# Piecewise interleaving of the high and low expert weight halves in the DRAM split table, with one store per piece and re-indexed expert matmuls

A Trainium2 kernel in raw Bass, reviewed for correctness before it was run.

## The reference

~~~python
import numpy as np
import jax
import jax.numpy as jnp
def _softmax(x, axis=-1):
    return jax.nn.softmax(x, axis=axis)
def _gelu(x):
    return jax.nn.gelu(x, approximate=True)
def _silu(x):
    return jax.nn.silu(x)
def _sigmoid(x):
    return jax.nn.sigmoid(x)
def _layernorm(x, axis=-1, eps=1e-05):
    m = jnp.mean(x, axis=axis, keepdims=True)
    v = jnp.var(x, axis=axis, keepdims=True)
    return (x - m) / jnp.sqrt(v + eps)
def _scatter_add(tgt, idx, src, axis=0):
    return tgt.at[idx].add(src)
def _segment_sum(src, seg, n):
    return jax.ops.segment_sum(src, seg, n)
kernel_name = 'mk_gps_d1_gnn_r32_1caf4e'
def setup_inputs(seed: int=0):
    np.random.seed(seed)
    _w = jnp.asarray
    def _rec_inputs():
        import jax
        import jax.numpy as jnp
        _gk = jax.random.key(seed)
        x = -0.0003713 + 1 * jax.random.normal(jax.random.fold_in(_gk, 1), (3125, 256), jnp.float32)
        src = jax.random.randint(jax.random.fold_in(_gk, 2), (50000,), 0, 3125, jnp.int32)
        dst = jnp.minimum((3125 * jax.random.uniform(jax.random.fold_in(_gk, 3), (50000,)) ** 2.0).astype(jnp.int32), 99999)
        _o = jnp.argsort(dst, stable=True)
        src = src[_o]
        dst = dst[_o]
        edge_attr_128 = -5.16925e-05 + 1.00005 * jax.random.normal(jax.random.fold_in(_gk, 11), (50000, 128), jnp.float32)
        return (x, src, dst, edge_attr_128)
    x, src, dst, edge_attr_128 = _rec_inputs()
    def _L0_gnn_setup():
        import jax, jax.numpy as jnp
        import numpy as np
        N_NODES = 50000
        N_EDGES = 25000
        IN_DIM = 256
        OUT_DIM = 256
        EDGE_DIM = 128
        BN_EPS = 1e-05
        key = jax.random.key(seed)
        ks = jax.random.split(key, 10)
        s = lambda d: 1.0 / np.sqrt(d)
        return {'x': jax.random.normal(ks[0], (N_NODES, IN_DIM), dtype=jnp.float32), 'edge_index': jax.random.randint(ks[1], (2, N_EDGES), 0, N_NODES, dtype=jnp.int64), 'edge_attr': jax.random.normal(ks[2], (N_EDGES, EDGE_DIM), dtype=jnp.float32), 'W_edge': jax.random.uniform(ks[3], (EDGE_DIM, IN_DIM), jnp.float32, -s(EDGE_DIM), s(EDGE_DIM)), 'b_edge': jnp.zeros((IN_DIM,), jnp.float32), 'W1': jax.random.uniform(ks[4], (IN_DIM, OUT_DIM), jnp.float32, -s(IN_DIM), s(IN_DIM)), 'b1': jnp.zeros((OUT_DIM,), jnp.float32), 'W2': jax.random.uniform(ks[5], (OUT_DIM, OUT_DIM), jnp.float32, -s(OUT_DIM), s(OUT_DIM)), 'b2': jnp.zeros((OUT_DIM,), jnp.float32), 'eps': jnp.float32(0.0), 'gamma': jnp.ones((OUT_DIM,), jnp.float32), 'beta': jnp.zeros((OUT_DIM,), jnp.float32)}
    _L0_gnn_all = _L0_gnn_setup()
    _L0_gnn_in = {k: v for k, v in _L0_gnn_all.items() if k in ('W_edge', 'b_edge', 'W1', 'b1', 'W2', 'b2', 'eps', 'gamma', 'beta')}
    del _L0_gnn_all
    def _L0_mix_setup():
        import jax, jax.numpy as jnp
        import numpy as np
        NUM_HEADS = 8
        key = jax.random.key(seed)
        ks = jax.random.split(key, 5)
        B, N, C = (8, 512, 256)
        x = jax.random.normal(ks[0], (B, N, C), dtype=jnp.float32)
        Wq = jax.random.normal(ks[1], (C, C), dtype=jnp.float32) * 0.02
        Wkv = jax.random.normal(ks[2], (2 * C, C), dtype=jnp.float32) * 0.02
        Wproj = jax.random.normal(ks[3], (C, C), dtype=jnp.float32) * 0.02
        bproj = jnp.zeros((C,), dtype=jnp.float32)
        return {'x': x, 'Wq': Wq, 'Wkv': Wkv, 'Wproj': Wproj, 'bproj': bproj}
    _L0_mix_all = _L0_mix_setup()
    _L0_mix_in = {k: v for k, v in _L0_mix_all.items() if k in ('Wq', 'Wkv', 'Wproj', 'bproj')}
    del _L0_mix_all
    def _L0_ffn_setup():
        import jax, jax.numpy as jnp
        import numpy as np
        TOP_K = 2
        LN_EPS = 1e-05
        key = jax.random.key(seed)
        ks = jax.random.split(key, 8)
        B, S, D, E, H = (16, 1024, 256, 8, 1024)
        x = jax.random.normal(ks[0], (B, S, D), dtype=jnp.float32)
        Wr = jax.random.normal(ks[1], (D, E), dtype=jnp.float32) * 0.1
        br = jnp.zeros((E,), dtype=jnp.float32)
        ln_g = jnp.ones((E, D), dtype=jnp.float32)
        ln_b = jnp.zeros((E, D), dtype=jnp.float32)
        W1 = jax.random.normal(ks[2], (E, D, H), dtype=jnp.float32) * (1.0 / np.sqrt(D))
        b1 = jnp.zeros((E, H), dtype=jnp.float32)
        W2 = jax.random.normal(ks[3], (E, H, D), dtype=jnp.float32) * (1.0 / np.sqrt(H))
        b2 = jnp.zeros((E, D), dtype=jnp.float32)
        return {'x': x, 'Wr': Wr, 'br': br, 'ln_g': ln_g, 'ln_b': ln_b, 'W1': W1, 'b1': b1, 'W2': W2, 'b2': b2}
    _L0_ffn_all = _L0_ffn_setup()
    _L0_ffn_in = {k: v for k, v in _L0_ffn_all.items() if k in ('Wr', 'br', 'ln_g', 'ln_b', 'W1', 'b1', 'W2', 'b2')}
    del _L0_ffn_all
    return {'x': x, 'src': src, 'dst': dst, 'edge_attr_128': edge_attr_128, 'L0_gnn_W_edge': _L0_gnn_in['W_edge'], 'L0_gnn_b_edge': _L0_gnn_in['b_edge'], 'L0_gnn_W1': _L0_gnn_in['W1'], 'L0_gnn_b1': _L0_gnn_in['b1'], 'L0_gnn_W2': _L0_gnn_in['W2'], 'L0_gnn_b2': _L0_gnn_in['b2'], 'L0_gnn_eps': _L0_gnn_in['eps'], 'L0_gnn_gamma': _L0_gnn_in['gamma'], 'L0_gnn_beta': _L0_gnn_in['beta'], 'L0_mix_Wq': _L0_mix_in['Wq'], 'L0_mix_Wkv': _L0_mix_in['Wkv'], 'L0_mix_Wproj': _L0_mix_in['Wproj'], 'L0_mix_bproj': _L0_mix_in['bproj'], 'L0_ffn_Wr': _L0_ffn_in['Wr'], 'L0_ffn_br': _L0_ffn_in['br'], 'L0_ffn_ln_g': _L0_ffn_in['ln_g'], 'L0_ffn_ln_b': _L0_ffn_in['ln_b'], 'L0_ffn_W1': _L0_ffn_in['W1'], 'L0_ffn_b1': _L0_ffn_in['b1'], 'L0_ffn_W2': _L0_ffn_in['W2'], 'L0_ffn_b2': _L0_ffn_in['b2']}
def reference(x, src, dst, edge_attr_128, L0_gnn_W_edge, L0_gnn_b_edge, L0_gnn_W1, L0_gnn_b1, L0_gnn_W2, L0_gnn_b2, L0_gnn_eps, L0_gnn_gamma, L0_gnn_beta, L0_mix_Wq, L0_mix_Wkv, L0_mix_Wproj, L0_mix_bproj, L0_ffn_Wr, L0_ffn_br, L0_ffn_ln_g, L0_ffn_ln_b, L0_ffn_W1, L0_ffn_b1, L0_ffn_W2, L0_ffn_b2):
    import jax
    import jax.numpy as jnp
    def _L0_gnn_ref(x, edge_index, edge_attr, W_edge, b_edge, W1, b1, W2, b2, eps, gamma, beta):
        import jax, jax.numpy as jnp
        import numpy as np
        N_NODES = 50000
        N_EDGES = 25000
        IN_DIM = 256
        OUT_DIM = 256
        EDGE_DIM = 128
        BN_EPS = 1e-05
        src, dst = (edge_index[0], edge_index[1])
        e = edge_attr @ W_edge + b_edge
        msg = jax.nn.relu(x[src] + e)
        agg = jax.ops.segment_sum(msg, dst, num_segments=x.shape[0])
        h = (1.0 + eps) * x + agg
        h = jax.nn.relu(h @ W1 + b1) @ W2 + b2
        mean = jnp.mean(h, axis=0)
        var = jnp.var(h, axis=0)
        h = (h - mean) * jax.lax.rsqrt(var + BN_EPS) * gamma + beta
        return jax.nn.relu(h)
    def _L0_mix_ref(x, Wq, Wkv, Wproj, bproj):
        import jax, jax.numpy as jnp
        import numpy as np
        NUM_HEADS = 8
        B, N, C = x.shape
        h = NUM_HEADS
        d = C // h
        q = jnp.einsum('bnc,oc->bno', x, Wq).reshape(B, N, h, d).transpose(0, 2, 1, 3)
        kv = jnp.einsum('bnc,oc->bno', x, Wkv).reshape(B, N, 2, h, d)
        k = kv[:, :, 0].transpose(0, 2, 1, 3)
        v = kv[:, :, 1].transpose(0, 2, 1, 3)
        q = jax.nn.elu(q) + 1.0
        k = jax.nn.elu(k) + 1.0
        k_sum = k.sum(axis=2)
        D_inv = 1.0 / jnp.maximum(jnp.einsum('bhnd,bhd->bhn', q, k_sum), 1e-06)
        context = jnp.einsum('bhnd,bhne->bhde', k, v)
        attn = jnp.einsum('bhnd,bhde->bhne', q, context) * D_inv[..., None]
        out = attn.transpose(0, 2, 1, 3).reshape(B, N, C)
        out = jnp.einsum('bnc,oc->bno', out, Wproj) + bproj
        return out
    def _L0_ffn_ref(x, Wr, br, ln_g, ln_b, W1, b1, W2, b2):
        import jax, jax.numpy as jnp
        import numpy as np
        TOP_K = 2
        LN_EPS = 1e-05
        B, S, D = x.shape
        N = B * S
        xt = x.reshape(N, D)
        logits = xt @ Wr + br
        probs = jax.nn.softmax(logits, axis=-1)
        top_p, top_idx = jax.lax.top_k(probs, TOP_K)
        weights = top_p / top_p.sum(axis=-1, keepdims=True)
        mu = xt.mean(axis=-1, keepdims=True)
        var = ((xt - mu) ** 2).mean(axis=-1, keepdims=True)
        xn = (xt - mu) * jax.lax.rsqrt(var + LN_EPS)
        xe = xn[None, :, :] * ln_g[:, None, :] + ln_b[:, None, :]
        h = jax.nn.gelu(jnp.einsum('end,edh->enh', xe, W1) + b1[:, None, :], approximate=False)
        y = jnp.einsum('enh,ehd->end', h, W2) + b2[:, None, :]
        y_tok = jnp.transpose(y, (1, 0, 2))
        sel = jnp.take_along_axis(y_tok, top_idx[:, :, None], axis=1)
        out = (weights[:, :, None] * sel).sum(axis=1)
        return out.reshape(B, S, D)
    edge_index = jnp.stack([src, dst])
    xn = _layernorm(x, axis=-1)
    x = x + _L0_gnn_ref(xn, edge_index, edge_attr_128, L0_gnn_W_edge, L0_gnn_b_edge, L0_gnn_W1, L0_gnn_b1, L0_gnn_W2, L0_gnn_b2, L0_gnn_eps, L0_gnn_gamma, L0_gnn_beta) + _L0_mix_ref(xn[None], L0_mix_Wq, L0_mix_Wkv, L0_mix_Wproj, L0_mix_bproj)[0]
    x = x + _L0_ffn_ref(_layernorm(x, axis=-1)[None], L0_ffn_Wr, L0_ffn_br, L0_ffn_ln_g, L0_ffn_ln_b, L0_ffn_W1, L0_ffn_b1, L0_ffn_W2, L0_ffn_b2)[0]
    return x
_drawn_inputs = setup_inputs
def setup_inputs(seed=0):
    import zlib
    import numpy as np
    out = dict(_drawn_inputs(seed))
    spreads = {'L0_gnn_b_edge': (0.0, 0.1),
     'L0_gnn_b1': (0.0, 0.337),
     'L0_gnn_b2': (0.0, 0.8),
     'L0_gnn_gamma': (1.0, 0.2),
     'L0_gnn_beta': (0.0, 0.1),
     'L0_mix_bproj': (0.0, 0.1),
     'L0_ffn_br': (0.0, 0.1),
     'L0_ffn_ln_g': (1.0, 0.2),
     'L0_ffn_ln_b': (0.0, 0.1),
     'L0_ffn_b1': (0.0, 0.1),
     'L0_ffn_b2': (0.0, 0.1)}
    factors = {'L0_mix_Wq': 8.0, 'L0_mix_Wkv': 5.633, 'L0_mix_Wproj': 5.581}
    for name, (base, spread) in spreads.items():
        noise = np.random.default_rng([zlib.crc32(name.encode()), seed]).standard_normal(out[name].shape)
        drawn = base * np.exp(spread * noise) if base else spread * noise
        out[name] = jnp.asarray(drawn.astype(out[name].dtype))
    for name, factor in factors.items():
        out[name] = (out[name] * factor).astype(out[name].dtype)
    return out
~~~

## The kernel before

This version passed the check below.

Parts that the change does not touch are left out, as marked.

~~~python
import concourse.bass as bass
from concourse import mybir
from contextlib import ExitStack
F32 = mybir.dt.float32
F32R = mybir.dt.float32r
I32 = mybir.dt.int32
ALU = mybir.AluOpType
ACT = mybir.ActivationFunctionType
AX = mybir.AxisListType
PE = mybir.EngineType.PE
DVE = mybir.EngineType.DVE
ACT_ENGINE = mybir.EngineType.Activation
POOL = mybir.EngineType.Pool
P = 128
NODES, DIM = 3125, 256
EDGES, EDGE_DIM = 50000, 128
EXPERTS, HIDDEN = 8, 1024
HEAD_DIM = 32
HALVES = DIM // P
TILE = 125
TILES = NODES // TILE
CHUNK_TILES = 5
CHUNKS = TILES // CHUNK_TILES
GT = 6
GROUP = GT * P
GROUPS = -(-EDGES // GROUP)
TAIL = EDGES - (GROUPS - 1) * GROUP
PAIRS = GT // 2
PIECES = 4
DEN0 = 2 * TILES + 1
NB = 2
WINDOW = P
WINDOWS = -(-NODES // WINDOW)
COLS = 448
COL_CHUNKS = -(-NODES // COLS)
NODES_PAD = COLS * COL_CHUNKS
H_COLS = NODES_PAD + WINDOW
SLOTS = (2 * NODES + EXPERTS * (P - 1)) // P
LIST = P // 2
MAIN = SLOTS - 4
TOKS = 4
YS = 4
W_COLS = HALVES * HIDDEN + HIDDEN // P * DIM
W_PIECE = 512
RAWS = 3
STORE_LAG = 6
W_PIECES = W_COLS // W_PIECE
SPLITS = EXPERTS * W_PIECES
CONST_DMAS = 10
WEIGHT_DMAS = 7
SPLIT = 3
XROWS = 2 * CHUNKS * EXPERTS
STAGES = 4
LEAD = ((0,), (1, 2), (3, 4))
FAR = 8192
LN_EPS = 1e-5
DMA_ROWS = 112
assert TAIL <= P and GROUPS % 2 == 0 and SLOTS <= LIST and YS == TOKS and MAIN % TOKS == 0 and MAIN % 2 == 0 and CHUNKS % 2 == 1 and 2 * (TILES + COL_CHUNKS) + 2 == GROUPS == SPLITS + 2
class Chain:
    def __init__(self, eng, sem, base=0):
# ... lines 61 to 65 left out
def build(nc, a, out):
    with ExitStack() as ctx:
        def sb(name, shape, dt=F32):
            return ctx.enter_context(nc.sbuf_tensor(name, shape, dt))
        def sem(name):
            return ctx.enter_context(nc.semaphore(name))
        node_table = nc.dram_tensor("node_table", [NODES, DIM], F32).ap()
        token_table = nc.dram_tensor("token_table", [NODES, DIM], F32).ap()
        split_table = nc.dram_tensor("split_table", [EXPERTS, P, 2 * W_COLS], F32).ap()
# ... lines 75 to 81 left out
        work = sb("work", [P, 9216])
        wts_offset = next_offset()
        wts = sb("wts", [P, 10752])
        def view(t, lo, *dims):
            n = 1
            for d in dims:
                n *= d
            v = t[:, lo:lo + n]
            if len(dims) == 2:
                v = v.rearrange("p (a b) -> p a b", b=dims[1])
            if len(dims) == 3:
                v = v.rearrange("p (a b c) -> p a b c", b=dims[1], c=dims[2])
            return v
        ea = view(work, 0, 2, GT, EDGE_DIM)
        xg_work = view(work, 1536, 2, GT, DIM)
        xg = [xg_work[:, 0], xg_work[:, 1]]
        msg = view(work, 4608, 2, GT, DIM)
        onehot = view(work, 7680, 2, GT, P)
        table_stage = view(work, 1536, STAGES * CHUNK_TILES, DIM).rearrange("p (u t) d -> p u t d", u=STAGES)
        w_natural = view(work, 7168, 8, DIM)
        z1 = view(work, 0, 2, HALVES, COLS)
        y_cur = [view(work, o, HALVES, CHUNK_TILES * TILE) for o in (0, 1250, 5120, 6370, 7620)]
        ob = view(work, 6400, 2, 2 * CHUNK_TILES, P)
        oa = view(work, 0, 2, 2 * CHUNK_TILES, P)
        rt = view(work, 0, 6, TILES, EXPERTS)
        oh = work[:, 5120:5120 + 4 * CHUNK_TILES * LIST].rearrange("p (u s t c) -> p u s t c", u=2, s=2, t=CHUNK_TILES)
        tok = view(work, 0, TOKS, DIM)
        xeT = view(work, 1024, 2, HALVES, P)
        hid = view(work, 1536, 2, HIDDEN)
        ys = view(work, 3584, YS, DIM)
        raw = [wts[:, u * W_PIECE:(u + 1) * W_PIECE] for u in range(RAWS)]
        raw_hi = [nc.alloc_sbuf_tensor_at(f"raw_hi{u}", [P, W_PIECE], F32R, offset=wts_offset + 4 * (RAWS + u) * W_PIECE)
                  for u in range(RAWS)]
        raw_lo = [nc.alloc_sbuf_tensor_at(f"raw_lo{u}", [P, W_PIECE], F32R, offset=wts_offset + 4 * (2 * RAWS + u) * W_PIECE)
                  for u in range(RAWS)]
        bias = view(wts, 5376, 2, HIDDEN + DIM)
        wsplit = nc.alloc_sbuf_tensor_at("wsplit", [P, 2, 2 * W_COLS], F32R, offset=hT_offset)
        xeT_hi = nc.alloc_sbuf_tensor_at("xeT_hi", [P, 2, HALVES, P], F32R, offset=work_offset + 4 * 5120)
        xeT_lo = nc.alloc_sbuf_tensor_at("xeT_lo", [P, 2, HALVES, P], F32R, offset=work_offset + 4 * 5632)
        hidT_hi = nc.alloc_sbuf_tensor_at("hidT_hi", [P, HIDDEN // P, P], F32R, offset=work_offset + 4 * 6144)
        hidT_lo = nc.alloc_sbuf_tensor_at("hidT_lo", [P, HIDDEN // P, P], F32R, offset=work_offset + 4 * 7168)
        h_hi = nc.alloc_sbuf_tensor_at("h_hi", [P, 2, HALVES, COLS], F32R, offset=work_offset + 4 * 1792)
        h_lo = nc.alloc_sbuf_tensor_at("h_lo", [P, 2, HALVES, COLS], F32R, offset=work_offset + 4 * 3584)
        z_hi = nc.alloc_sbuf_tensor_at("z_hi", [P, 2, HALVES, COLS], F32R, offset=work_offset + 4 * 5376)
        z_lo = nc.alloc_sbuf_tensor_at("z_lo", [P, 2, HALVES, COLS], F32R, offset=work_offset + 4 * 7168)
        early = wts[:, 5376:]
        dst_i = early[0:GROUPS, 0:GROUP].bitcast(I32)
        dst_f = early[0:GROUPS, 768:768 + GROUP]
        rel = early[0:GROUPS, 1536:1536 + GROUP]
        src_i = early[0:GROUPS, 2304:2304 + GROUP].bitcast(I32)
        src_f = early[0:GROUPS, 3072:3072 + GROUP]
        span = early[0:GROUPS, 3840:3840 + GROUP]
        qn = view(early, 2304, HALVES, COLS)
        dinv = view(early, 3200, 2, HALVES, COLS)
        relT = sb("relT", [P, GROUPS, GT])
        srcT = sb("srcT", [P, GROUPS, GT], I32)
        idx_cur = sb("idx_cur", [P, GT], I32)
        base_row = sb("base_row", [1, P], I32)
        miss_i = sb("miss_i", [1, 1], I32)
        gstat = sb("gstat", [GROUPS, 4])
        w_edge = sb("w_edge", [P, DIM])
        eaT = sb("eaT", [P, 2, GT, P])
        w1 = sb("w1", [P, HALVES, DIM])
# ... lines 145 to 148 left out
        w2_hi = sb("w2_hi", [P, HALVES, DIM], F32R)
        w2_lo = nc.alloc_sbuf_tensor_at("w2_lo", [P, HALVES, DIM], F32R, offset=w2_offset)
        wqT = sb("wqT", [P, HALVES, DIM])
        wkvT = sb("wkvT", [P, HALVES, 2 * DIM])
# ... lines 153 to 205 left out
        banks = ctx.enter_context(nc.psum_tensor("banks", [P, 8 * 512], F32))
# ... lines 207 to 312 left out
        lists_ready = sem("lists_ready")
        raw_in = [sem(f"raw_in{u}") for u in range(RAWS)]
        raw_high = sem("raw_high")
        raw_low = sem("raw_low")
        split_stored = [sem(f"split_stored{u}") for u in range(RAWS)]
        w_in = [sem(f"w_in{u}") for u in range(2)]
        bias_in = [sem(f"bias_in{u}") for u in range(2)]
# ... lines 320 to 340 left out
        def experts_of(engine, j, n):
            return nc.values_load_multi_w_load_instructions(ej_i[0:1, bass.ds(j + 3, n)], engines=(engine,), min_val=0,
                                                            max_val=EXPERTS - 1)[1]
        def by_fives(nodes, c):
# ... lines 345 to 350 left out
        def load_edges(sp, g, n, u, fresh):
            if not fresh:
                sp.wait_ge(eaT_ps, n - 1)
            rows = a["edge_attr_128"][bass.ds(g * GROUP, GROUP), :].rearrange("(p j) d -> p (j d)", j=GT)
            sp.dma_start(ea[:, u].rearrange("p j d -> p (j d)"), rows).then_inc(ea_in[u], 16)
        def load_tail(sp, n, u):
# ... lines 357 to 415 left out
        def mark_window(dve, g, u):
            nc.vector.tensor_tensor(onehot[:, u], iota_f[:].unsqueeze(1).to_broadcast([P, GT, P]),
                                    relT[:, bass.ds(g, 1)].rearrange("p a j -> p (a j)").unsqueeze(2).to_broadcast([P, GT, P]),
                                    ALU.is_equal).then_inc(onehot_ready, 1)
        def mark_from_psum(dve, g, u):
# ... lines 421 to 437 left out
        def add_window(dve, n, start, mixed, fresh=False):
            dve.wait_ge(agg_ready, n + 1)
            if not fresh:
                dve.wait_ge(agg_read, n)
            dve.wait_ge(mx_h, mixed)
            w = hT[:, :, bass.ds(start, WINDOW)]
            nc.vector.tensor_tensor(w, bank[5][:, 0:DIM].rearrange("p (h c) -> p h c", h=HALVES),
                                    w, ALU.add).then_inc(agg_read, 1)
        def mixed_by(n):
            return min(TILES, n // 2 + 1)
        def rounds_of(b):
            return len(range(b, GROUPS, NB))
        def raw_piece(i):
            e, q = i // W_PIECES, i % W_PIECES
            first = HALVES * HIDDEN // W_PIECE
            if q < first:
                k, c = q * W_PIECE // HIDDEN, q * W_PIECE % HIDDEN
                return a["L0_ffn_W1"][e][k * P:(k + 1) * P, c:c + W_PIECE], raw[i % RAWS]
            rows = W_PIECE // DIM * P
            return (a["L0_ffn_W2"][e][(q - first) * rows:(q - first + 1) * rows, :].rearrange("(c p) d -> p c d", p=P),
                    raw[i % RAWS].rearrange("p (c d) -> p c d", d=DIM))
        def load_raw(sp, i):
            if i >= RAWS:
                sp.wait_ge(raw_low, i - RAWS + 1)
            d, s = raw_piece(i)
            sp.dma_start(s, d).then_inc(raw_in[i % RAWS], 16)
        def store_split(sp, i):
            e, lo = i // W_PIECES, i % W_PIECES * W_PIECE
            sp.wait_ge(raw_low, i + 1)
            sp.dma_start(split_table[e, :, lo:lo + W_PIECE], raw_hi[i % RAWS][:].bitcast(F32)).then_inc(split_stored[i % RAWS], 16)
            sp.dma_start(split_table[e, :, W_COLS + lo:W_COLS + lo + W_PIECE], raw_lo[i % RAWS][:].bitcast(F32)).then_inc(split_stored[i % RAWS], 16)
        def round_high(act, i):
            act.wait_ge(raw_in[i % RAWS], 16 * (i // RAWS + 1))
            if i >= RAWS:
                act.wait_ge(split_stored[i % RAWS], 32 * (i // RAWS))
            nc.scalar.copy(raw_hi[i % RAWS][:], raw[i % RAWS]).then_inc(raw_high, 1)
        def round_low(dve, i):
            dve.wait_ge(raw_high, i + 1)
            if i >= RAWS:
                dve.wait_ge(split_stored[i % RAWS], 32 * (i // RAWS))
            nc.vector.tensor_tensor(raw_lo[i % RAWS][:], raw[i % RAWS], raw_hi[i % RAWS][:].bitcast(F32), ALU.subtract
                                    ).then_inc(raw_low, 1)
        def load_weights(sp, e):
            sp.dma_start(wsplit[:, e % 2].bitcast(F32), split_table[e]).then_inc(w_in[e % 2], 16)
        def load_biases(sp, e):
            sp.dma_start(bias[:, e % 2, 0:HIDDEN], a["L0_ffn_b1"][e].partition_broadcast(P)).then_inc(bias_in[e % 2], 16)
            sp.dma_start(bias[:, e % 2, HIDDEN:HIDDEN + DIM], a["L0_ffn_b2"][e].partition_broadcast(P)).then_inc(bias_in[e % 2], 16)
        @block.sync
        def _(sp):
            def load_x(c):
                for d, s in node_rows(a["x"], xs[:, c * CHUNK_TILES:(c + 1) * CHUNK_TILES], c):
                    sp.dma_start(s, d).then_inc(x_in[c], 16)
            load_x(0)
            sp.wait_ge(ids_memset, 2)
            for name, t in (("dst", dst_i), ("src", src_i)):
                v = a[name]
                full = (GROUPS - 1) * GROUP
                sp.dma_start(t[0:GROUPS - 1], v[0:full].rearrange("(g e) -> g e", e=GROUP)).then_inc(ids_in, 16)
                sp.dma_start(t[GROUPS - 1:GROUPS, 0:TAIL], v[full:EDGES].unsqueeze(0)).then_inc(ids_in, 16)
            load_x(2)
            load_x(4)
            weights = [
                (w_natural[:, 0:2], a["L0_mix_Wq"].rearrange("(r p) c -> p r c", p=P)),
                (w_natural[:, 2:6], a["L0_mix_Wkv"].rearrange("(r p) c -> p r c", p=P)),
                (w_natural[:, 6:8], a["L0_mix_Wproj"].rearrange("(r p) c -> p r c", p=P)),
                (w_edge[:], a["L0_gnn_W_edge"]),
                (w1[:], a["L0_gnn_W1"].rearrange("(k p) c -> p k c", p=P)),
                (w2[:], a["L0_gnn_W2"].rearrange("(k p) c -> p k c", p=P)),
                (eps1[:], a["L0_gnn_eps"].partition_broadcast(P)),
            ]
            assert len(weights) == WEIGHT_DMAS
            for s, d in weights:
                sp.dma_start(s, d).then_inc(weights_in, 16)
            load_edges(sp, 0, 0, 0, True)
            load_edges(sp, 1, 1, 1, True)
            loads = [(br[:], a["L0_ffn_br"].partition_broadcast(P))]
            for n, name in enumerate(("L0_gnn_b1", "L0_gnn_b2", "L0_gnn_gamma", "L0_gnn_beta", "L0_mix_bproj")):
                loads.append((cvec[:, n], a[name].rearrange("(h p) -> p h", p=P)))
            for t, name in ((ln_g, "L0_ffn_ln_g"), (ln_b, "L0_ffn_ln_b")):
                for h in range(HALVES):
                    loads.append((t[:, :, h], a[name][:, h * P:(h + 1) * P].rearrange("e p -> p e")))
            assert len(loads) == CONST_DMAS
            for c in range(CHUNKS):
                sp.wait_ge(rows_ready, c + 1)
                for d, s in node_rows(node_table, table_stage[:, c % STAGES], c):
                    sp.dma_start(d, s).then_inc(rows_stored[c % STAGES], 16)
            for i in range(RAWS):
                load_raw(sp, i)
            for n in range(2, GROUPS - 1):
# ... lines 527 to 530 left out
                if n >= STORE_LAG:
                    store_split(sp, n - STORE_LAG)
                if n >= RAWS + 3:
                    load_raw(sp, n - 3)
                c = n - 2 * TILES - 1
# ... lines 536 to 538 left out
            load_tail(sp, GROUPS - 1, 1)
            for i in range(GROUPS - 4, SPLITS):
                load_raw(sp, i)
            for i in range(GROUPS - 1 - STORE_LAG, SPLITS):
                store_split(sp, i)
            sp.wait_ge(miss_known, 1)
            again = sp.value_load(miss_i[0:1, 0:1], min_val=0, max_val=1)
            with sp.If(again > 0):
                with sp.Fori(0, WINDOWS) as w:
                    n0 = (w + 1) * GROUPS
                    with sp.Fori(0, GROUPS - 1) as g:
                        load_edges(sp, g, n0 + g + 1, 0, False)
                    load_tail(sp, n0 + GROUPS, 0)
            with sp.Else():
                sp.nop()
            sp.wait_ge(edges_done, 1)
            load_biases(sp, 0)
            sp.wait_ge(ao_ps, 2 * COL_CHUNKS)
            load_biases(sp, 1)
            def store_x1(c):
                sp.wait_ge(x1_ready, 3 * c + 3)
                for d, s in node_rows(out, xs[:, c * CHUNK_TILES:(c + 1) * CHUNK_TILES], c):
                    sp.dma_start(d, s).then_inc(x1_stored[c], 16)
            def store_tokens(c):
                sp.wait_ge(tk_ready, c + 1)
                for d, s in node_rows(token_table, xs[:, c * CHUNK_TILES:(c + 1) * CHUNK_TILES], c):
                    sp.dma_start(d, s).then_inc(tk_stored, 16)
            for c in range(CHUNKS - 2):
                store_x1(c)
            for u in range(RAWS):
                sp.wait_ge(split_stored[u], 32 * len(range(u, SPLITS, RAWS)))
            sp.wait_ge(y_first, 1)
            sp.wait_ge(y_sum, CHUNKS - 1)
            load_weights(sp, 0)
            for c in range(CHUNKS - 2, CHUNKS):
                store_x1(c)
            for c in range(CHUNKS):
                store_tokens(c)
            def weights_there(e):
                sp.wait_ge(bias_in[e % 2], 32 * (e // 2 + 1))
                sp.wait_ge(w_in[e % 2], 16 * (e // 2 + 1))
                sp.sem_inc(w_ready, 1)
            sp.wait_ge(tk_stored, 32 * CHUNKS)
            for e in range(1, EXPERTS):
                if e == 2:
                    sp.wait_ge(lists_ready, 1)
                if e >= 2:
                    done = sp.value_load(first_i[0:1, e - 1:e], min_val=1, max_val=SLOTS)
                    sp.wait_ge(y_b, done)
                    load_biases(sp, e)
                load_weights(sp, e)
                if e == 1:
                    weights_there(0)
                weights_there(e)
            sp.wait_ge(acc_in, 16 * MAIN)
            second = sp.value_load(more_i[0:1, 0:1], min_val=0, max_val=1)
            with sp.If(second > 0):
                sp.wait_ge(acc_in, 16 * SLOTS)
# ... lines 597 to 599 left out
        def _(pool):
# ... lines 601 to 624 left out
            for u in range(STAGES):
                pool.wait_ge(rows_stored[u], 32 * len(range(u, CHUNKS, STAGES)))
            pool.wait_ge(tables_ready, 5)
            for n in range(GROUPS):
# ... lines 629 to 631 left out
                for j in range(tiles):
                    pool.indirect_dma_start(out=xg[n % NB][0:rows, j], out_offset=None, in_=node_table,
                                            in_offset=bass.IndirectOffsetOnAxis(ap=srcT[0:rows, n, j:j + 1], axis=0)
                                            ).then_inc(xg_in[n % NB][j // 2], 16)
            pool.wait_ge(miss_known, 1)
            again = pool.value_load(miss_i[0:1, 0:1], min_val=0, max_val=1)
            with pool.If(again > 0):
                with pool.Fori(0, WINDOWS) as w:
                    with pool.Fori(0, GROUPS) as g:
                        m = w * GROUPS + g
                        pool.wait_ge(sums_done, PAIRS * (m + GROUPS))
                        for q in range(PAIRS):
                            pool.wait_ge(xg_in[0][q], 32 * (m + rounds_of(0)))
                        nc.gpsimd.tensor_copy(idx_cur[:], srcT[:, bass.ds(g, 1)].rearrange("p a j -> p (a j)")
                                              ).then_inc(idx_ready, 1)
                        pool.wait_ge(idx_ready, m + 1)
                        pool.sem_inc(pool_passed, 1)
                        for j in range(GT):
                            pool.indirect_dma_start(out=xg[0][:, j], out_offset=None, in_=node_table,
                                                    in_offset=bass.IndirectOffsetOnAxis(ap=idx_cur[:, j:j + 1], axis=0)
                                                    ).then_inc(xg_in[0][j // 2], 16)
            with pool.Else():
# ... lines 654 to 662 left out
            def fetch(j, r, u, fresh):
                pool.wait_ge(tok_in[u], 16 * r)
                nc.gpsimd.tensor_copy(tokc[:, u:u + 1], tok_i[:, bass.ds(j, 1)]).then_inc(cur_ready, 1)
                pool.wait_ge(cur_ready, j + 1)
                if not fresh:
                    pool.wait_ge(tok_T, j - TOKS + 1)
                pool.sem_inc(pool_passed, 1)
                pool.indirect_dma_start(out=tok[:, u], out_offset=None, in_=token_table,
                                        in_offset=bass.IndirectOffsetOnAxis(ap=tokc[:, u:u + 1], axis=0)
                                        ).then_inc(tok_in[u], 16)
            def put(j, u, b, fresh=False):
                if not fresh:
                    pool.wait_ge(acc_in, 16 * j)
                nc.gpsimd.tensor_copy(rowc[:, u:u + 1], row_i[:, bass.ds(j, 1)]).then_inc(row_ready, 1)
                pool.wait_ge(row_ready, j + 1)
                pool.wait_ge(y_w, j + 1)
                pool.sem_inc(pool_passed, 1)
                pool.indirect_dma_start(out=out, out_offset=bass.IndirectOffsetOnAxis(ap=rowc[:, u:u + 1], axis=0),
                                        in_=ys[:, b], in_offset=None, bounds_check=NODES - 1, oob_is_err=False,
                                        compute_op=ALU.add).then_inc(acc_in, 16)
# ... lines 683 to 703 left out
        def _(pe):
# ... lines 705 to 717 left out
            def x_route(c):
                if c == 0:
                    pe.wait_ge(wc_ready, 2)
                pe.wait_ge(xT_copied, 3 * c + 3)
                lo = c * CHUNK_TILES * TILE
                for j, (a0, n) in enumerate(((0, SPLIT), (SPLIT, CHUNK_TILES - SPLIT))):
                    first = XROWS - EXPERTS - (j * CHUNKS + c) * EXPERTS
                    for h in range(HALVES):
                        last = nc.tensor.matmul(bank[7][0:XROWS, 0:n * TILE], wc_rows[:, h, first:first + XROWS],
                                                qT[:, h, lo + a0 * TILE:lo + (a0 + n) * TILE], start=(c == 0 and j == 0 and h == 0),
                                                stop=(c == CHUNKS - 1), skip_group_check=True)
                last.then_inc(xw_done, 1)
# ... lines 730 to 876 left out
            def mlp1(c, u):
                pe.wait_ge(w12_low, 2)
                pe.wait_ge(h_low, c)
                for o in range(HALVES):
                    pe.wait_ge(z1_ready, 2 * (c - 1) + o + 1)
                    for k in range(HALVES):
                        for m, (w, h) in enumerate(((w1_hi, h_hi), (w1_lo, h_hi), (w1_hi, h_lo))):
                            last = nc.tensor.matmul(bank[o][:, 0:COLS], w[:, k, o * P:(o + 1) * P], h[:, u, k],
                                                    start=(k == 0 and m == 0), stop=(k == 1 and m == 2))
                    last.then_inc(z1_ps, 1)
            def mlp2(c, u):
                pe.wait_ge(w12_low, 2)
                for o in range(HALVES):
                    if c >= 1:
                        pe.wait_ge(z2_ready, 2 * (c - 1) + o + 1)
                    for k in range(HALVES):
                        pe.wait_ge(z_low, 2 * c + k + 1)
                        for m, (w, z) in enumerate(((w2_hi, z_hi), (w2_lo, z_hi), (w2_hi, z_lo))):
                            last = nc.tensor.matmul(bank[2 + o][:, 0:COLS], w[:, k, o * P:(o + 1) * P], z[:, u, k],
                                                    start=(k == 0 and m == 0), stop=(k == 1 and m == 2))
# ... lines 897 to 938 left out
                pe.wait_ge(ob_ready, 2 * c + 2)
                pe.wait_ge(ids_marked, 2 * c + 2)
                pe.wait_ge(oa_ready, 2 * c + 2)
                for t in range(2 * CHUNK_TILES):
                    last = nc.tensor.matmul(bank[1][:, 0:2 * LIST], ob[0:TILE, u, t], oa[0:TILE, u, t],
                                            start=False, stop=True, skip_group_check=True)
                last.then_inc(list_step, 1)
            for c in range(CHUNKS):
                collect(c, c % 2)
            keep_busy(3, 14)
            pe.wait_ge(lists_ready, 1)
            def slot_transpose(j, u, r, fresh):
                pe.wait_ge(tok_in[u], 16 * (r + 1))
                if not fresh:
                    pe.wait_ge(xeT_half, 2 * j)
                for k in range(HALVES):
                    last = nc.tensor.transpose(bank[0][:, k * P:(k + 1) * P], tok[:, u, k * P:(k + 1) * P], ident[:])
                last.then_inc(tok_T, 1)
            def slot_up(j, u, e, fresh):
                pe.wait_ge(xeT_low, j + 1)
                pe.wait_ge(w_ready, e + 1)
                par = e % 2
                for c in range(2):
                    if not fresh:
                        pe.wait_ge(hid_b, 2 * (j - 1) + c + 1)
                    w_set = wsplit[:, bass.ds(par, 1)].rearrange("p a c -> p (a c)")
                    for k in range(HALVES):
                        for m, (x, lo) in enumerate(((xeT_hi, 0), (xeT_hi, W_COLS), (xeT_lo, 0))):
                            w = w_set[:, lo + k * HIDDEN + c * 512:lo + k * HIDDEN + (c + 1) * 512]
                            last = nc.tensor.matmul(bank[1 + c][:], x[:, u, k], w,
                                                    start=(k == 0 and m == 0), stop=(k == 1 and m == 2))
                    last.then_inc(hid_ps, 1)
            def slot_hidden_transpose(j, u, fresh):
                for c in range(2):
                    pe.wait_ge(hid_g, 2 * j + c + 1)
                    if not fresh:
                        pe.wait_ge(hidT_low, 2 * (j - 1) + c + 1)
                    for k in range(4):
                        last = nc.tensor.transpose(bank[3 + c][:, k * P:(k + 1) * P],
                                                   hid[:, u, (4 * c + k) * P:(4 * c + k + 1) * P], ident[:])
                    last.then_inc(hidT_ps, 1)
            def slot_down(j, e, fresh):
                par = e % 2
                if not fresh:
                    pe.wait_ge(y_b, j)
                w_set = wsplit[:, bass.ds(par, 1)].rearrange("p a c -> p (a c)")
                w_pair = wsplit[:, bass.ds(par, 1)].rearrange("p a (s c) -> p (a s) c", s=2)
                y_pair = bank[5][:].rearrange("p (s c) -> p s c", s=2)
                for k in range(HIDDEN // P):
                    if k % 4 == 0:
                        pe.wait_ge(hidT_low, 2 * j + k // 4 + 1)
                    lo = HALVES * HIDDEN + k * DIM
                    nc.tensor.matmul(y_pair, hidT_hi[:, k], w_pair[:, :, lo:lo + DIM], start=(k == 0), stop=False,
                                     skip_group_check=True)
                    last = nc.tensor.matmul(bank[5][:, 0:DIM], hidT_lo[:, k], w_set[:, lo:lo + DIM], start=False,
                                            stop=(k == HIDDEN // P - 1), skip_group_check=True)
                last.then_inc(y_ps, 1)
            def slot_step(j, u, tok_u, r, e_here, e_next, fresh=False):
                slot_hidden_transpose(j, u, fresh)
                slot_up(j + 1, 1 - u, e_next, False)
                slot_transpose(j + 2, tok_u, r, False)
                slot_down(j, e_here, fresh)
            def slots(j0, n):
                fresh = j0 == 0
                e0, e1 = experts_of(PE, j0, 2)
                slot_transpose(j0, 0, j0 // TOKS, fresh)
                slot_up(j0, 0, e0, fresh)
                slot_transpose(j0 + 1, 1, j0 // TOKS, False)
                slot_step(j0, 0, 2, j0 // TOKS, e0, e1, fresh)
                if n > 4:
                    with pe.Fori(0, (n - 4) // 4) as i:
                        e = list(experts_of(PE, j0 + 4 * i + 1, 3))
                        for k in range(4):
                            if k == 2:
                                e += experts_of(PE, j0 + 4 * i + 4, 2)
                            slot_step(j0 + 4 * i + 1 + k, (k + 1) % 2, (k + 3) % TOKS, j0 // TOKS + i + (k + 3) // TOKS,
                                      e[k], e[k + 1])
                j = j0 + n - 3
                e0, e1, e2 = experts_of(PE, j, 3)
                slot_step(j, 1, TOKS - 1, (j0 + n) // TOKS - 1, e0, e1)
                slot_hidden_transpose(j + 1, 0, False)
                slot_up(j + 2, 1, e2, False)
# ... lines 1021 to 1030 left out
        def _(act):
# ... lines 1032 to 1038 left out
            def normalise_x(r, chunks):
                lo, hi = chunks[0] * CHUNK_TILES, (chunks[-1] + 1) * CHUNK_TILES
                act.wait_ge(var_ready, r + 1)
                nc.scalar.activation(ln[0:TILE, 3, lo:hi], ln[0:TILE, 2, lo:hi], ACT.Sqrt).then_inc(sd_ready, 1)
                act.wait_ge(ln_ready, r + 1)
                for t in range(lo, hi):
                    nc.scalar.activation(xs[0:TILE, t], xs[0:TILE, t], ACT.Identity, bias=ln[0:TILE, 5, t:t + 1],
                                         scale=ln[0:TILE, 4, t:t + 1]).then_inc(xn_ready, 1)
            def copy_xT(c):
                act.wait_ge(xT_ps, c + 1)
                for b, m in enumerate((2, 2, 1)):
                    t = c * CHUNK_TILES + 2 * b
                    nc.scalar.copy(qT[:, :, t * TILE:(t + m) * TILE].rearrange("p h (m c) -> p h m c", m=m),
# ... lines 1052 to 1223 left out
            def slot_high(j, u, fresh):
                act.wait_ge(xeT_half, 2 * j + 2)
                if not fresh:
                    act.wait_ge(hid_ps, 2 * (j - 1))
                nc.scalar.copy(xeT_hi[:, u], xeT[:, u]).then_inc(xe_hi, 1)
            def slot_weigh(j, b):
                act.wait_ge(y_b, j + 1)
                nc.scalar.activation(ys[:, b], ys[:, b], ACT.Identity, scale=slot_f[:, 1, bass.ds(j, 1)]).then_inc(y_w, 1)
            def slot_step(j, u, b, fresh=False):
                slot_copy(j, fresh)
# ... lines 1234 to 1260 left out
        def _(dve):
            step = Chain(dve, dve_chain)
            def moments_to_ln(chain, t, n):
                s = st[0:TILE, bass.ds(t, n)].rearrange("p t s -> p s t")
                L = ln[0:TILE, :, bass.ds(t, n)]
                chain(nc.vector.tensor_tensor(L[:, 0], s[:, 1], s[:, 4], ALU.subtract))
# ... lines 1267 to 1274 left out
            def norm_of_x(r, chunks):
                lo, n = chunks[0] * CHUNK_TILES, len(chunks) * CHUNK_TILES
                for c in chunks:
                    dve.wait_ge(x_in[c], 32)
                    for t in range(c * CHUNK_TILES, (c + 1) * CHUNK_TILES):
                        last = nc.vector.bn_stats(st[0:TILE, t], xs[0:TILE, t])
                step(last)
                moments_to_ln(step, lo, n)
                dve.sem_inc(var_ready, 1)
                dve.wait_ge(sd_ready, r + 1)
                step(nc.vector.reciprocal(ln[0:TILE, 4, lo:lo + n], ln[0:TILE, 3, lo:lo + n]))
                nc.vector.scalar_tensor_tensor(out=ln[0:TILE, 5, lo:lo + n], in0=ln[0:TILE, 1, lo:lo + n], scalar=-0.5,
                                               in1=ln[0:TILE, 4, lo:lo + n], op0=ALU.mult, op1=ALU.mult).then_inc(ln_ready, 1)
            def add_bias(c):
                dve.wait_ge(xn_ready, CHUNK_TILES * (c + 1))
# ... lines 1290 to 1424 left out
            for n in range(GROUPS - 2, GROUPS):
                add_window(dve, n, starts[n % GT], TILES)
            round_low(dve, SPLITS - 1)
            again = dve.value_load(miss_i[0:1, 0:1], min_val=0, max_val=1)
            with dve.If(again > 0):
# ... lines 1430 to 1507 left out
            dve.wait_ge(xw_T, 1)
            for j, (lo, n) in enumerate(((0, SPLIT), (SPLIT, CHUNK_TILES - SPLIT))):
                part = bank[7][0:TILE, 0:n * XROWS].rearrange("p (k j c e) -> p j c k e", k=n, j=2, c=CHUNKS)[:, j]
                nc.vector.tensor_tensor(lg[:, :, lo:lo + n], part,
                                        sd0[:, :, lo:lo + n].unsqueeze(3).to_broadcast([TILE, CHUNKS, n, EXPERTS]), ALU.mult
                                        ).then_inc(xw_scaled, 1)
            dve.wait_ge(xw_scaled, 2)
            dve.wait_ge(y_relu, 2)
            nc.vector.tensor_tensor(y_cur[0], y_cur[0], qT[:, :, 0:CHUNK_TILES * TILE], ALU.add).then_inc(y_first, 1)
            for c in range(CHUNKS):
                for b, m in enumerate((2, 2, 1)):
                    q, t = 3 * c + b, c * CHUNK_TILES + 2 * b
                    dve.wait_ge(y_T, q + 1)
# ... lines 1521 to 1532 left out
            L = [ln[0:TILE, k] for k in range(8)]
# ... lines 1534 to 1550 left out
            R, S = rt[0:TILE], rs[0:TILE]
# ... lines 1552 to 1570 left out
            X = ex[0:TILE]
# ... lines 1572 to 1629 left out
            def slot_scale(j, u, e, fresh):
# ... lines 1631 to 1633 left out
                for k in range(HALVES):
                    g = ln_g[:, bass.ds(e, 1), k]
                    b = ln_b[:, bass.ds(e, 1), k]
                    nc.vector.tensor_scalar(xeT[:, u, k], bank[0][:, k * P:(k + 1) * P], g, b, ALU.mult, ALU.add
                                            ).then_inc(xeT_half, 1)
            def slot_bias(j, u, e, fresh):
                for c in range(2):
                    dve.wait_ge(hid_ps, 2 * j + c + 1)
                    if not fresh:
                        dve.wait_ge(hidT_ps, 2 * (j - 1))
                    b1 = bias[:, bass.ds(e % 2, 1), c * 512:(c + 1) * 512].rearrange("p a c -> p (a c)")
                    nc.vector.tensor_tensor(hid[:, u, c * 512:(c + 1) * 512], bank[1 + c][:], b1, ALU.add).then_inc(hid_b, 1)
            def slot_copy(j, fresh):
                for c in range(2):
                    dve.wait_ge(hidT_high, 2 * j + c + 1)
                    if not fresh:
                        dve.wait_ge(y_ps, j)
                    nc.vector.tensor_tensor(hidT_lo[:, 4 * c:4 * c + 4], bank[3 + c][:].rearrange("p (k c) -> p k c", k=4),
                                            hidT_hi[:, 4 * c:4 * c + 4].bitcast(F32), ALU.subtract).then_inc(hidT_low, 1)
            def slot_low(j, u, fresh):
                dve.wait_ge(xe_hi, j + 1)
                if not fresh:
                    dve.wait_ge(hid_ps, 2 * (j - 1))
                nc.vector.tensor_tensor(xeT_lo[:, u], xeT[:, u], xeT_hi[:, u].bitcast(F32), ALU.subtract).then_inc(xeT_low, 1)
            def slot_out(j, e):
                dve.wait_ge(y_ps, j + 1)
# ... lines 1660 to 1691 left out
_INS = ['x', 'src', 'dst', 'edge_attr_128', 'L0_gnn_W_edge', 'L0_gnn_b_edge', 'L0_gnn_W1', 'L0_gnn_b1', 'L0_gnn_W2',
# ... lines 1693 to 1695 left out
def kernel(**inputs):
# ... lines 1697 to 1702 left out
    for name in _INS:
        a = _np.ascontiguousarray(inputs[name])
        arrays[f"in_{name}"] = a
        args[name] = nc.dram_tensor(f"in_{name}", a.shape, _mybir.dt.from_np(a.dtype), kind="ExternalInput").ap()
    out = nc.dram_tensor("out_0", (NODES, DIM), F32, kind="ExternalOutput").ap()
# ... lines 1708 to 1711 left out
~~~

## The change

The expert weights are split into a float32r high part and a float32r remainder, staged in SBUF and written to `split_table` for the expert phase. This version places each slot's high and low halves side by side, so that one contiguous 1024-column DMA stores both instead of two 512-column DMAs. The table therefore holds high and low alternating in 512-column pieces. The semaphore counts fall from 32 to 16 per piece, and the up and down projections index the new layout.

~~~diff
--- before.py
+++ after.py
@@ -109,12 +109,13 @@
         xeT = view(work, 1024, 2, HALVES, P)
         hid = view(work, 1536, 2, HIDDEN)
         ys = view(work, 3584, YS, DIM)
         raw = [wts[:, u * W_PIECE:(u + 1) * W_PIECE] for u in range(RAWS)]
-        raw_hi = [nc.alloc_sbuf_tensor_at(f"raw_hi{u}", [P, W_PIECE], F32R, offset=wts_offset + 4 * (RAWS + u) * W_PIECE)
+        raw_hi = [nc.alloc_sbuf_tensor_at(f"raw_hi{u}", [P, W_PIECE], F32R, offset=wts_offset + 4 * (RAWS + 2 * u) * W_PIECE)
                   for u in range(RAWS)]
-        raw_lo = [nc.alloc_sbuf_tensor_at(f"raw_lo{u}", [P, W_PIECE], F32R, offset=wts_offset + 4 * (2 * RAWS + u) * W_PIECE)
+        raw_lo = [nc.alloc_sbuf_tensor_at(f"raw_lo{u}", [P, W_PIECE], F32R, offset=wts_offset + 4 * (RAWS + 2 * u + 1) * W_PIECE)
                   for u in range(RAWS)]
+        raw_pair = [wts[:, (RAWS + 2 * u) * W_PIECE:(RAWS + 2 * u + 2) * W_PIECE] for u in range(RAWS)]
         bias = view(wts, 5376, 2, HIDDEN + DIM)
         wsplit = nc.alloc_sbuf_tensor_at("wsplit", [P, 2, 2 * W_COLS], F32R, offset=hT_offset)
         xeT_hi = nc.alloc_sbuf_tensor_at("xeT_hi", [P, 2, HALVES, P], F32R, offset=work_offset + 4 * 5120)
         xeT_lo = nc.alloc_sbuf_tensor_at("xeT_lo", [P, 2, HALVES, P], F32R, offset=work_offset + 4 * 5632)
@@ -461,21 +462,20 @@
                 sp.wait_ge(raw_low, i - RAWS + 1)
             d, s = raw_piece(i)
             sp.dma_start(s, d).then_inc(raw_in[i % RAWS], 16)
         def store_split(sp, i):
-            e, lo = i // W_PIECES, i % W_PIECES * W_PIECE
+            e, lo = i // W_PIECES, i % W_PIECES * 2 * W_PIECE
             sp.wait_ge(raw_low, i + 1)
-            sp.dma_start(split_table[e, :, lo:lo + W_PIECE], raw_hi[i % RAWS][:].bitcast(F32)).then_inc(split_stored[i % RAWS], 16)
-            sp.dma_start(split_table[e, :, W_COLS + lo:W_COLS + lo + W_PIECE], raw_lo[i % RAWS][:].bitcast(F32)).then_inc(split_stored[i % RAWS], 16)
+            sp.dma_start(split_table[e, :, lo:lo + 2 * W_PIECE], raw_pair[i % RAWS]).then_inc(split_stored[i % RAWS], 16)
         def round_high(act, i):
             act.wait_ge(raw_in[i % RAWS], 16 * (i // RAWS + 1))
             if i >= RAWS:
-                act.wait_ge(split_stored[i % RAWS], 32 * (i // RAWS))
+                act.wait_ge(split_stored[i % RAWS], 16 * (i // RAWS))
             nc.scalar.copy(raw_hi[i % RAWS][:], raw[i % RAWS]).then_inc(raw_high, 1)
         def round_low(dve, i):
             dve.wait_ge(raw_high, i + 1)
             if i >= RAWS:
-                dve.wait_ge(split_stored[i % RAWS], 32 * (i // RAWS))
+                dve.wait_ge(split_stored[i % RAWS], 16 * (i // RAWS))
             nc.vector.tensor_tensor(raw_lo[i % RAWS][:], raw[i % RAWS], raw_hi[i % RAWS][:].bitcast(F32), ALU.subtract
                                     ).then_inc(raw_low, 1)
         def load_weights(sp, e):
             sp.dma_start(wsplit[:, e % 2].bitcast(F32), split_table[e]).then_inc(w_in[e % 2], 16)
@@ -565,9 +565,9 @@
                     sp.dma_start(d, s).then_inc(tk_stored, 16)
             for c in range(CHUNKS - 2):
                 store_x1(c)
             for u in range(RAWS):
-                sp.wait_ge(split_stored[u], 32 * len(range(u, SPLITS, RAWS)))
+                sp.wait_ge(split_stored[u], 16 * len(range(u, SPLITS, RAWS)))
             sp.wait_ge(y_first, 1)
             sp.wait_ge(y_sum, CHUNKS - 1)
             load_weights(sp, 0)
             for c in range(CHUNKS - 2, CHUNKS):
@@ -962,10 +962,11 @@
                     if not fresh:
                         pe.wait_ge(hid_b, 2 * (j - 1) + c + 1)
                     w_set = wsplit[:, bass.ds(par, 1)].rearrange("p a c -> p (a c)")
                     for k in range(HALVES):
-                        for m, (x, lo) in enumerate(((xeT_hi, 0), (xeT_hi, W_COLS), (xeT_lo, 0))):
-                            w = w_set[:, lo + k * HIDDEN + c * 512:lo + k * HIDDEN + (c + 1) * 512]
+                        for m, (x, lo) in enumerate(((xeT_hi, 0), (xeT_hi, W_PIECE), (xeT_lo, 0))):
+                            first = 2 * (k * HIDDEN + c * W_PIECE) + lo
+                            w = w_set[:, first:first + W_PIECE]
                             last = nc.tensor.matmul(bank[1 + c][:], x[:, u, k], w,
                                                     start=(k == 0 and m == 0), stop=(k == 1 and m == 2))
                     last.then_inc(hid_ps, 1)
             def slot_hidden_transpose(j, u, fresh):
@@ -981,17 +982,17 @@
                 par = e % 2
                 if not fresh:
                     pe.wait_ge(y_b, j)
                 w_set = wsplit[:, bass.ds(par, 1)].rearrange("p a c -> p (a c)")
-                w_pair = wsplit[:, bass.ds(par, 1)].rearrange("p a (s c) -> p (a s) c", s=2)
                 y_pair = bank[5][:].rearrange("p (s c) -> p s c", s=2)
                 for k in range(HIDDEN // P):
                     if k % 4 == 0:
                         pe.wait_ge(hidT_low, 2 * j + k // 4 + 1)
-                    lo = HALVES * HIDDEN + k * DIM
+                    piece, lo = (HALVES * HIDDEN + k * DIM) // W_PIECE, k * DIM % W_PIECE
+                    w_pair = w_set[:, 2 * piece * W_PIECE:2 * (piece + 1) * W_PIECE].rearrange("p (s c) -> p s c", s=2)
                     nc.tensor.matmul(y_pair, hidT_hi[:, k], w_pair[:, :, lo:lo + DIM], start=(k == 0), stop=False,
                                      skip_group_check=True)
-                    last = nc.tensor.matmul(bank[5][:, 0:DIM], hidT_lo[:, k], w_set[:, lo:lo + DIM], start=False,
+                    last = nc.tensor.matmul(bank[5][:, 0:DIM], hidT_lo[:, k], w_pair[:, 0, lo:lo + DIM], start=False,
                                             stop=(k == HIDDEN // P - 1), skip_group_check=True)
                 last.then_inc(y_ps, 1)
             def slot_step(j, u, tok_u, r, e_here, e_next, fresh=False):
                 slot_hidden_transpose(j, u, fresh)
~~~

## The check

The check is the build for the chip, then a run in the instruction-level simulator with its race detector on. The run must end, and the outputs must be finite and agree with the reference within bounds. The ways it can end:

A. it passes
B. a data race: two accesses to the same memory (SBUF, PSUM or DRAM) that nothing orders, a PSUM bank conflict among them
C. a semaphore race: a wait that different increments can meet, or an increment or clear that is not ordered with a wait and can change what the wait sees
D. deadlock or hang: instructions wait on each other for ever, whether the build finds the cycle, the simulator stops, or the run times out
E. NaN or inf turns up in an output or on the way
F. wrong values: finite, but they differ from the reference by more than the check allows
G. a read of memory that was never written or still holds another tile's data, or an access out of bounds
H. the build refuses the kernel: no space, an operand or instruction that the hardware rules do not allow, or a check of the builder such as low-precision accumulation
I. the chip stops the program with an error

## The review, before the run

**Staging addresses.** `wts` has 10752 columns. `raw` takes 0–1535. With `RAWS + 2 * u`, the high halves start at 1536, 2560 and 3584, and the low halves at 2048, 3072 and 4096. The last one ends at 4608, below `bias` and `early` at 5376. `raw_pair[u]` is columns 1536+1024u to 2560+1024u, exactly slot u's high half then its low half. The total footprint is unchanged. The pair is read through `wts` while the halves are written through aliases at fixed offsets; both name the same bytes.

**Store against producers.** `store_split` waits `raw_low >= i + 1`. DVE increments that after waiting `raw_high >= i + 1`, so both halves are complete when the single DMA reads them.

**Slot reuse.** For i >= 3, `round_high` and `round_low` wait `split_stored[i % RAWS] >= 16 * (i // RAWS)`. Before trip i the slot has had i // 3 stores of 16 each, so the wait means all of them have landed. Store i+3 cannot be issued until `round_low(i+3)` has passed that wait, so two stores never share a semaphore in flight. ACT's overwrite of `raw_hi` also follows DVE's read of it, through `raw_low`, the store and its completion.

**Final count.** SP waits `16 * len(range(u, SPLITS, RAWS))`, that is 22, 21 and 21 stores for 64 pieces. All three visible kinds of wait on `split_stored` were changed, and a stale 32 left anywhere would hang. `load_weights` follows these waits, so the DRAM write and read are ordered.

**SP order.** Issue order is the same as before. The tail still resolves: `load_raw(62)` needs `round_low(59)`, which needs store 56, issued at n=62. `load_raw(63)` needs `round_low(60)`, which needs store 57, issued at n=63. No new cycle appears.

**Table bounds.** `lo = i % W_PIECES * 2 * W_PIECE` runs from 0 to 7168, and 7168+1024 = 8192 = `2 * W_COLS`. Eight pieces tile the row exactly, so no column of `wsplit` is left unwritten.

**Up projection.** W1 piece q holds half k = q // 2 and columns c*512 with c = q % 2. Its table column is q*1024 = 2*(k*1024 + c*512), which is `first` with `lo` 0. Adding `W_PIECE` gives the low half. The three products remain hi·hi, hi·lo and lo·hi.

**Down projection.** A W2 piece holds 256 rows rearranged by `"(c p) d -> p c d"`, so row block k lies in piece 4 + k//2 at column (k%2)*256. The code gives (2048 + 256k)//512 = 4 + k//2 and `k * DIM % W_PIECE`, which match. For k=5 that is piece 6, table column 6144, `lo` 256; high is at 6400 and low at 6912. `w_pair[:, :, lo:lo + DIM]` then steps 512 between halves, and `w_pair[:, 0, ...]` selects high for the `hidT_lo` product.

**Access patterns.** `w_pair` is now a slice of the runtime-indexed `w_set`, split into [2, 512]. The operand is still 128 partitions by 2 by 256 with unit inner step; only the outer step falls from 4096 to 512. Runtime slicing of `w_set` was already used. Dim 0 remains the partition dimension.

**PSUM.** Bank 5 keeps its flags: `start` only at k==0 over the whole 512-column pair, then accumulation. Banks 1 and 2 are likewise unchanged, and so are their semaphores. The Trainium skill's PSUM page says a first matmul clears bits over the whole bank; there is still one such clear per group here.

**Numerics.** Values, rounding and order of summation are the same.

**Least trusted place.** The new `slot_down` indexing, with its slice and rearrange of a runtime access pattern, is the least trusted; the formula closes for every k. Next is an unseen user of `split_stored` or of `wts` columns 1536–4607.

A 92%, B 2%, C 1%, D 1%, E 0.5%, F 1.5%, G 0.5%, H 1.3%, I 0.2%.

Forecast: A

## The result

The version read memory that it had not written, or went out of bounds.

~~~text
RuntimeError: Attempt to read data for sbuf tensor wts (id: 10) accessed memory that's potentially conflicting with
  - raw_hi0_49 (line 113, 
~~~

## The repair

A later version passed the same check. Against the failing version:

~~~diff
--- before.py
+++ after.py
@@ -104,23 +104,22 @@
         ob = view(work, 6400, 2, 2 * CHUNK_TILES, P)
         oa = view(work, 0, 2, 2 * CHUNK_TILES, P)
         rt = view(work, 0, 6, TILES, EXPERTS)
         oh = work[:, 5120:5120 + 4 * CHUNK_TILES * LIST].rearrange("p (u s t c) -> p u s t c", u=2, s=2, t=CHUNK_TILES)
         tok = view(work, 0, TOKS, DIM)
         xeT = view(work, 1024, 2, HALVES, P)
         hid = view(work, 1536, 2, HIDDEN)
         ys = view(work, 3584, YS, DIM)
         raw = [wts[:, u * W_PIECE:(u + 1) * W_PIECE] for u in range(RAWS)]
-        raw_hi = [nc.alloc_sbuf_tensor_at(f"raw_hi{u}", [P, W_PIECE], F32R, offset=wts_offset + 4 * (RAWS + 2 * u) * W_PIECE)
-                  for u in range(RAWS)]
-        raw_lo = [nc.alloc_sbuf_tensor_at(f"raw_lo{u}", [P, W_PIECE], F32R, offset=wts_offset + 4 * (RAWS + 2 * u + 1) * W_PIECE)
-                  for u in range(RAWS)]
-        raw_pair = [wts[:, (RAWS + 2 * u) * W_PIECE:(RAWS + 2 * u + 2) * W_PIECE] for u in range(RAWS)]
+        raw_split = [nc.alloc_sbuf_tensor_at(f"raw_split{u}", [P, 2, W_PIECE], F32R, offset=wts_offset + 4 * (RAWS + 2 * u) * W_PIECE)
+                     for u in range(RAWS)]
+        raw_hi = [t[:, 0] for t in raw_split]
+        raw_lo = [t[:, 1] for t in raw_split]
         bias = view(wts, 5376, 2, HIDDEN + DIM)
         wsplit = nc.alloc_sbuf_tensor_at("wsplit", [P, 2, 2 * W_COLS], F32R, offset=hT_offset)
         xeT_hi = nc.alloc_sbuf_tensor_at("xeT_hi", [P, 2, HALVES, P], F32R, offset=work_offset + 4 * 5120)
         xeT_lo = nc.alloc_sbuf_tensor_at("xeT_lo", [P, 2, HALVES, P], F32R, offset=work_offset + 4 * 5632)
         hidT_hi = nc.alloc_sbuf_tensor_at("hidT_hi", [P, HIDDEN // P, P], F32R, offset=work_offset + 4 * 6144)
         hidT_lo = nc.alloc_sbuf_tensor_at("hidT_lo", [P, HIDDEN // P, P], F32R, offset=work_offset + 4 * 7168)
         h_hi = nc.alloc_sbuf_tensor_at("h_hi", [P, 2, HALVES, COLS], F32R, offset=work_offset + 4 * 1792)
         h_lo = nc.alloc_sbuf_tensor_at("h_lo", [P, 2, HALVES, COLS], F32R, offset=work_offset + 4 * 3584)
         z_hi = nc.alloc_sbuf_tensor_at("z_hi", [P, 2, HALVES, COLS], F32R, offset=work_offset + 4 * 5376)
@@ -459,19 +458,19 @@
                     raw[i % RAWS].rearrange("p (c d) -> p c d", d=DIM))
         def load_raw(sp, i):
             if i >= RAWS:
                 sp.wait_ge(raw_low, i - RAWS + 1)
             d, s = raw_piece(i)
             sp.dma_start(s, d).then_inc(raw_in[i % RAWS], 16)
         def store_split(sp, i):
             e, lo = i // W_PIECES, i % W_PIECES * 2 * W_PIECE
             sp.wait_ge(raw_low, i + 1)
-            sp.dma_start(split_table[e, :, lo:lo + 2 * W_PIECE], raw_pair[i % RAWS]).then_inc(split_stored[i % RAWS], 16)
+            sp.dma_start(split_table[e, :, lo:lo + 2 * W_PIECE], raw_split[i % RAWS][:].rearrange("p s c -> p (s c)").bitcast(F32)).then_inc(split_stored[i % RAWS], 16)
         def round_high(act, i):
             act.wait_ge(raw_in[i % RAWS], 16 * (i // RAWS + 1))
             if i >= RAWS:
                 act.wait_ge(split_stored[i % RAWS], 16 * (i // RAWS))
             nc.scalar.copy(raw_hi[i % RAWS][:], raw[i % RAWS]).then_inc(raw_high, 1)
         def round_low(dve, i):
             dve.wait_ge(raw_high, i + 1)
             if i >= RAWS:
                 dve.wait_ge(split_stored[i % RAWS], 16 * (i // RAWS))
~~~

## Why

The cause is the pair of lines that read the staged halves under a different tensor than the one that wrote them:

`raw_pair = [wts[:, (RAWS + 2 * u) * W_PIECE:(RAWS + 2 * u + 2) * W_PIECE] for u in range(RAWS)]`

`sp.dma_start(split_table[e, :, lo:lo + 2 * W_PIECE], raw_pair[i % RAWS]).then_inc(split_stored[i % RAWS], 16)`

The halves are written under other names. ACT writes `raw_hi[i % RAWS]` in `round_high`, and DVE writes `raw_lo[i % RAWS]` in `round_low`. Both are separate tensors made with `nc.alloc_sbuf_tensor_at` over part of `wts`.

For slot 0 the numbers are these. `raw_hi0` starts at byte 4 * 3 * 512 = 6144 past `wts_offset`, which is columns 1536 to 2047 of `wts`. `raw_lo0` is columns 2048 to 2559. `raw_pair[0]` is `wts[:, 1536:2560]`, exactly those bytes under the name `wts`.

The first split store in SP's order is `store_split(sp, 0)`, reached at n = `STORE_LAG` = 6. It waits `raw_low >= 1`, so both halves of slot 0 have been written by then. The DMA then reads them as `wts`, and the simulator refuses: "Attempt to read data for sbuf tensor wts". It names `raw_hi0_49` and line 113, which by the hunk header `@@ -109,12 +109,13 @@` is the `raw_hi` allocation. The semaphores order the accesses correctly. The refusal is about which tensor the bytes belong to.

Other printed reads through `wts` do not explain it. `raw` lies in columns 0 to 1535, and `bias` and `early` begin at 5376, clear of the aliases. The version before the change also read `raw` through `wts` beside live aliases and passed, so the tool judges overlapping bytes rather than the whole tensor. That version stored `raw_hi[i % RAWS][:].bitcast(F32)` and `raw_lo[i % RAWS][:].bitcast(F32)`, each under its own name.

The repair makes one tensor per slot, `raw_split{u}` of `[P, 2, W_PIECE]`, at the offset where `raw_hi{u}` stood. `raw_hi` and `raw_lo` become its slices `t[:, 0]` and `t[:, 1]`. The store reads `raw_split[i % RAWS][:].rearrange("p s c -> p (s c)").bitcast(F32)`. The writers and the reader now share one tensor, and `raw_pair` is gone.

No byte address, order or value moves, so the repair satisfies the checker's ownership rule; by the code there was no bad data to cure. The `.bitcast(F32)` only keeps the element type of the DMA equal to the table's. The old stores had it too, and the message names tensors rather than types.

Every changed line of the repair belongs to it. The table layout, the counts of 16 and the matmul indexing are the same in the failing and the repaired version, and the repaired version passed.

The message is cut off after "line 113,", so the rest of its list is not shown. It does not give the trip; store 0 follows from SP's order. Nor does it say whether a write or the allocation itself gives the bytes to the alias. The version before bears on that: it read `table_stage` through `work` over columns 1536 to 6655, where `h_hi` is laid from column 1792, and passed, so an alias laid over the bytes is not by itself refused.

## On a chip

Probably only the checker objects: the DMA would read the addresses that ACT and DVE had written, with `raw_low` ordering the read and `split_stored` ordering the reuse. This rests on the code and on the Trainium skill's DMA page, where a descriptor tells an engine to move a number of bytes from one address to another; no run on a chip is shown.

## The review in hindsight

The review stood on the faulty spot and closed it: "The pair is read through `wts` while the halves are written through aliases at fixed offsets; both name the same bytes." It assumed that equal addresses are enough, and did not ask whether the simulator lets one tensor read bytes that another tensor owns. G received 0.5%.

The visible code gave the hint. `round_low` reads the high half as `raw_hi[i % RAWS][:].bitcast(F32)`, and both deleted stores read each half under its own name. `slot_copy` and `slot_low` likewise read `hidT_hi` and `xeT_hi` back under their own names with a bitcast. `raw_pair` was the one place in the change that read alias-written bytes through the underlying tensor.

The review's closing suspicion of "an unseen user" of `wts` columns 1536–4607 pointed at the right bytes but at the wrong user. The reader was the new store itself. Its arithmetic on table columns, piece numbers and the counts of 16 agrees with the repaired version, which keeps those lines and passed.

## What to carry to other kernels

When several tensors are laid over the same SBUF bytes, list for every read the tensor name that last wrote those bytes as well as the address. Here the simulator refused a read under another name although the addresses matched and semaphores ordered the accesses. When a change merges two transfers into one, make the staging buffer one tensor, let the writers use slices of it, and read the whole through the same tensor.
